# A change to a kernel

A Trainium2 kernel in raw Bass. Each change is traced through the code before it is run; then its result is given, and at the end why.

## The inputs

From the reference program:

~~~python
kernel_name = 'mk_xattn_ffn_d4_seqx_r8_3784f4'
~~~

The reference program's inputs, by name, type and shape:

~~~text
x: float32 [8, 256, 128]
ctx_1024: float32 [8, 512, 128]
fside_BxS2_0: float32 [8, 512]
mask_Bx1xSxS2_ik0: int32 [8, 1, 256, 512]
mask_BxS2_bf1: bool [8, 512]
L0_ffn_router_w: float32 [16, 128]
L0_ffn_router_b: float32 [16]
L0_ffn_w1: float32 [512, 128]
L0_ffn_b1: float32 [512]
L0_ffn_w2: float32 [128, 512]
L0_ffn_b2: float32 [128]
L1_xattn_Wv: float32 [128, 128]
L1_xattn_Wk: float32 [128, 128]
L1_xattn_Wq: float32 [128, 128]
L1_xattn_Wo: float32 [128, 128]
L1_xattn_bo: float32 [128]
L1_ffn_norm1_w: float32 [128]
L1_ffn_w1: float32 [512, 128]
L1_ffn_act_scale: float32 [1]
L1_ffn_act_bias: float32 [1]
L1_ffn_norm2_w: float32 [512]
L1_ffn_w2: float32 [128, 512]
L2_xattn_Wq: float32 [1024, 128]
L2_xattn_Wkv: float32 [2048, 128]
L2_xattn_Wout: float32 [128, 1024]
L2_xattn_b_out: float32 [128]
L2_ffn_wqkv: float32 [2, 128, 1536]
L2_ffn_q_scale: float32 [2, 64]
L2_ffn_k_scale: float32 [2, 64]
L2_ffn_wo: float32 [2, 512, 128]
L2_ffn_ln_g: float32 [2, 128]
L2_ffn_ln_b: float32 [2, 128]
L2_ffn_w1: float32 [2, 128, 682]
L2_ffn_b1: float32 [2, 682]
L2_ffn_w2: float32 [2, 341, 128]
L2_ffn_b2: float32 [2, 128]
L3_xattn_wq: float32 [128, 128]
L3_xattn_bq: float32 [128]
L3_xattn_wk: float32 [128, 128]
L3_xattn_bk: float32 [128]
L3_xattn_wv: float32 [128, 128]
L3_xattn_bv: float32 [128]
L3_xattn_wo: float32 [128, 128]
L3_xattn_bo: float32 [128]
L3_ffn_clip_x: float32 [1]
L3_ffn_clip_down: float32 [1]
L3_ffn_w_gate: float32 [352, 128]
L3_ffn_w_up: float32 [352, 128]
L3_ffn_w_down: float32 [128, 352]
~~~

## The kernel

This version passes the check below. Parts that the changes do not touch are left out, as marked.

~~~python
import numpy as np
import concourse.bass as bass
from concourse import mybir
from contextlib import ExitStack
F32 = mybir.dt.float32
BF16 = mybir.dt.bfloat16
I32 = mybir.dt.int32
U8 = mybir.dt.uint8
ACT = mybir.ActivationFunctionType
ALU = mybir.AluOpType
AX = mybir.AxisListType
P = 128
B = 8
D = 128
S = 256
# ... lines 16 to 27 left out
        self.before = 0
# ... lines 29 to 59 left out
class Machine:
    def __init__(self, nc, ctx, dram):
# ... lines 62 to 160 left out
        self.step = sig("step")
        self.act_step = sig("act_step")
# ... lines 163 to 165 left out
        self.consts = {}
def sbuf(m, ctx, name, shape, dt=F32):
    return ctx.enter_context(m.nc.sbuf_tensor(name, shape, dt))
def psum(m, ctx, name, shape, dt=F32):
    return ctx.enter_context(m.nc.psum_tensor(name, shape, dt))
# ... lines 171 to 175 left out
def load_constants(m, ctx):
    nc, d = m.nc, m.dram
    widths = dict(CONSTS)
    c = sbuf(m, ctx, "consts", [P, sum(widths.values())])
    m.consts_bf = sbuf(m, ctx, "consts_bf", [P, sum(widths[n] for n in CONSTS_BF)], BF16)
    at = at_bf = 0
    for name, w in CONSTS:
        m.consts[name] = c[:, at:at + w]
        if name == CONSTS_BF[0]:
            m.consts_source = c[:, at:at + m.consts_bf.shape[1]]
        if name in CONSTS_BF:
            m.consts[name + "_bf"] = m.consts_bf[:, at_bf:at_bf + w]
            at_bf += w
        at += w
    with nc.Block() as block:
        @block.sync
        def _(sp):
            sp.dma_start(m.x, d["x"].rearrange("(t p) d -> p t d", p=P)).then_inc(m.loaded.sem, 16)
            sp.dma_start(c[:, 0:FIRST_CONSTS], d["consts"][:, 0:FIRST_CONSTS]).then_inc(m.loaded.sem, 16)
            sp.dma_start(c[:, FIRST_CONSTS:], d["consts"][:, FIRST_CONSTS:]).then_inc(m.tables_loaded.sem, 16)
# ... lines 196 to 212 left out
class Norm:
# ... lines 214 to 243 left out
    def pool(self, pool, b):
        m, half = self.m, self.tiles // 2
        for w in range(2):
            pool.wait_ge(*m.var_eps.after(2 * b + w + 1))
            pool.tensor_tensor(self.rs[:, w * half:w * half + half], self.ve[:, w * half:w * half + half],
                               m.consts["minus_half"][:, 0:half], ALU.pow).then_inc(m.row_rstd.sem, 1)
# ... lines 250 to 253 left out
def l0_cross_attention(m):
    nc, d, x, k = m.nc, m.dram, m.x, m.consts
    with ExitStack() as ctx:
        sb = lambda name, shape, dt=F32: sbuf(m, ctx, f"{name}_l0x", shape, dt)
# ... lines 258 to 270 left out
        y_ps = [psum(m, ctx, f"y_ps{u}_l0x", [P, TPB * D]) for u in range(2)]
        with nc.Block() as block:
# ... lines 273 to 284 left out
                pool.memset(xnT[:, B * S:], 0.0).then_inc(m.zeroed.sem, 1)
                norm.pool(pool, 0)
            @block.vector
            def _(dve):
                norm.vector(dve, 0, 0, lambda j: x[:, j, :])
                def find_max(b, u, j):
                    dve.wait_ge(*m.scores_ready.after(TPB * b + j + 1))
                    dve.tensor_reduce(nmax[:, u, j:j + 1], s_ps[j][:], AX.X, ALU.max, negate=True).then_inc(m.max_ready.sem, 1)
                for j in range(TPB):
                    find_max(0, 0, j)
                with dve.Fori(0, PAIRS) as i:
                    for u in range(2):
                        b = 2 * i + u
                        for j in range(TPB):
                            dve.wait_ge(*m.turned.after(TPB * b + j + 1))
                            dve.tensor_copy(pT[j][:].rearrange("p c t -> p (c t)"), t_ps[j][:]).then_inc(m.turned_copied.sem, 1)
                            find_max(b + 1, 1 - u, j)
                        dve.wait_ge(*m.probs_ready.after(TPB * b + TPB))
                        dve.reciprocal(inv[:, u, :], sums[:, u, :]).then_inc(m.sums_inverted.sem, 1)
                        dve.wait_ge(*m.sums_inverted.after(b + 1))
                        dve.wait_ge(*m.pv_done.after(b + 1))
                        for j in range(TPB):
                            ins = dve.scalar_tensor_tensor(out=x[:, TPB * b + j, :], in0=y_ps[u][:, j * D:(j + 1) * D],
                                                           scalar=inv[:, u, j:j + 1], in1=x[:, TPB * b + j, :],
                                                           op0=ALU.mult, op1=ALU.add)
                        ins.then_inc(m.pv_copied.sem, 1)
                dve.wait_ge(*m.pv_copied.after(B))
            @block.scalar
            def _(act):
                turn_all(m, None, act, ring, first, None, xnT)
                def exponential(b, u, j):
                    act.wait_ge(*m.max_ready.after(TPB * b + j + 1))
                    act.activation(probs[j][:], s_ps[j][:], ACT.Exp, bias=nmax[:, u, j:j + 1],
                                   accum_out=sums[:, u, j:j + 1]).then_inc(m.probs_ready.sem, 1)
                act.wait_ge(*m.zeroed.after(1))
                for f in range(TURNS):
                    act.wait_ge(*ring.empty(*first(f)))
                for b in range(2):
                    act.activation(xs[b][:], xnT[:, b * S:(b + 1) * S], ACT.Copy).then_inc(m.h_moved.sem, 1)
                for j in range(TPB):
                    exponential(0, 0, j)
                with act.Fori(0, PAIRS) as i:
                    for u in range(2):
                        b = 2 * i + u
                        act.activation(xs[u][:], xnT[:, bass.ds((b + 2) * S, S)], ACT.Copy).then_inc(m.h_moved.sem, 1)
                        for j in range(TPB):
                            exponential(b + 1, 1 - u, j)
            @block.tensor
            def _(pe):
                turn_all(m, pe, None, ring, first, norm.xn[0], None)
                def scores(i, u, j):
                    b = 2 * i + u
                    if j == 0:
                        pe.wait_ge(*m.h_moved.after(b + 1))
                    pe.matmul(s_ps[j][:], xs[u][:, j * P:(j + 1) * P], ctxT[:, bass.ds(b * KV, KV)], start=True, stop=True)\
                        .then_inc(m.scores_ready.sem, 1)
                pe.wait_ge(*m.streamed[0].after(32))
                for j in range(TPB):
                    scores(0, 0, j)
                with pe.Fori(0, PAIRS) as i:
                    for u in range(2):
                        b = 2 * i + u
                        pe.wait_ge(*m.streamed[1 - u].after(32 * (i + u + 1)))
                        for j in range(TPB):
                            pe.wait_ge(*m.probs_ready.after(TPB * b + j + 1))
                            pe.wait_ge(*m.turned_copied.after(TPB * b + j - 1))
                            for c in range(CPB):
                                ins = pe.transpose(t_ps[j][:, c * P:(c + 1) * P], probs[j][:, c * P:(c + 1) * P], k["ident"])
                            ins.then_inc(m.turned.sem, 1)
                            scores(i + u, 1 - u, j)
                        pe.wait_ge(*m.pv_copied.after(b - 1))
                        for j in range(TPB):
                            pe.wait_ge(*m.turned_copied.after(TPB * b + j + 1))
                            for c in range(CPB):
                                ins = pe.matmul(y_ps[u][:, j * D:(j + 1) * D], pT[j][:, c, :], rows[:, bass.ds(CPB * b + c, 1), :],
                                                start=(c == 0), stop=(c == CPB - 1))
                        ins.then_inc(m.pv_done.sem, 1)
        norm.close(1)
        ring.close()
        for s, n in ((m.streamed[0], 32 * (PAIRS + 1)), (m.streamed[1], 32 * PAIRS), (m.zeroed, 1), (m.h_moved, B + 2),
# ... lines 365 to 370 stand in the diff
        if pe is not None:
            pe.wait_ge(*m.normed.after(4 * f + 4))
            pe.wait_ge(*ring.free(*at))
            for j in range(4):
                ins = pe.transpose(ring.bank(*at[1:])[:, j * P:(j + 1) * P], src[:, 4 * f + j, :], m.consts["ident"])
            ins.then_inc(ring.fills(*at[1:]), 1)
        if act is not None:
            act.wait_ge(*ring.full(*at))
            act.activation(dst[:, f * 512:(f + 1) * 512], ring.bank(*at[1:])[:], ACT.Copy).then_inc(ring.drains(*at[1:]), 1)
def l0_block_ffn(m):
    nc, d, x, k = m.nc, m.dram, m.x, m.consts
    pairs = m.first_pairs = FirstPairs(m)
    m.first_bits = FirstBits(m, pairs)
    keys = m.first_keys = FirstKeys(m, "l1x", biased=False)
    keys.takes(d["L1_xattn_Wk"])
    NB, TOP, HC = 16, 4, 4
    LOW, CHOSEN = -3.0e38, 3.0e38
    T, BT = B * S, 512
    STEPS, TS = T // BT, BT // P
    with ExitStack() as ctx:
        sb = lambda name, shape, dt=F32: sbuf(m, ctx, f"{name}_l0f", shape, dt)
        norm = Norm(m, ctx, NT, "l0f", buffers=1)
        router, router_b = sb("router", [P, NB]), sb("router_b", [P, NB])
        w1, b1 = sb("w1", [P, HC * P]), sb("b1", [P, HC])
        w2, b2 = sb("w2", [P, HC, D]), sb("b2", [P, 1])
        xnT = sb("xnT", [P, T])
        logits = sb("logits", [P, NT, NB + TOP])
        top = sb("top", [P, NT, 8])
        marked = sb("marked", [P, NT, NB + TOP])
        chosen, chosenT = sb("chosen", [P, NT, NB], BF16), sb("chosenT", [P, T], BF16)
        hT = sb("hT", [P, HC, T])
        yT = [sb(f"yT{u}", [P, BT]) for u in range(2)]
        TURNS = NT // 4
        LOGIT, HID = TURNS, 0
        CHOICE = STEPS * HC
        SPREAD = CHOICE + 2
        ring = Ring([psum(m, ctx, f"ring{n}_l0f", [P, BT]) for n in range(4)], m.filled, m.drained, HC // 2, lead=TURNS + 1)
        first = lambda f: (0, 0, f - ring.lead)
        yT_ps = [psum(m, ctx, f"yT_ps{u}_l0f", [P, BT]) for u in range(2)]
        y_ps = [psum(m, ctx, f"y_ps{u}_l0f", [P, BT]) for u in range(2)]
        assert STEPS == PAIRS
        with nc.Block() as block:
            @block.sync
            def _(sp):
                for dst, src in ((router[:], d["L0_ffn_router_w"]), (router_b[:], d["L0_ffn_router_b"][0].partition_broadcast(P)), (w1[:], d["L0_ffn_w1"]),
                                 (b2[:], d["L0_ffn_b2"].rearrange("o (p n) -> (o p) n", n=1)),
                                 (w2[:], d["L0_ffn_w2"].rearrange("(c p) d -> p c d", p=P))):
                    sp.dma_start(dst, src).then_inc(m.loaded.sem, 16)
                for c in range(HC):
                    sp.dma_start(b1[:, c:c + 1], d["L0_ffn_b1"][0, c * P:(c + 1) * P].rearrange("(p o) -> p o", o=1))\
                        .then_inc(m.loaded.sem, 16)
                keys.load(sp)
                keys.move(sp)
                sp.wait_ge(*m.loaded.after(16 * (5 + HC)))
            @block.gpsimd
            def _(pool):
                pool.memset(chosenT[:], 0.0).then_inc(m.zeroed.sem, 1)
                norm.pool(pool, 0)
                keys.gpsimd(pool)
            @block.vector
            def _(dve):
                norm.vector(dve, 0, 0, lambda j: x[:, j, :])
                dve.memset(logits[:, :, NB:], LOW).then_inc(m.step.sem, 1)
                at = first(LOGIT)
                dve.wait_ge(*ring.full(*at))
                dve.wait_ge(*m.loaded.after(16 * (5 + HC)))
                dve.tensor_tensor(logits[:, :, 0:NB], ring.bank(*at[1:])[:, 0:NT * NB].rearrange("p (t n) -> p t n", n=NB),
                                  router_b[:].unsqueeze(1).to_broadcast([P, NT, NB]), ALU.add)\
                    .then_inc(ring.drains(*at[1:]), 1)
                dve.wait_ge(*m.step.after(1))
                dve.wait_ge(*ring.empty(*at))
                dve.sem_inc(m.passed.sem, 1)
                for j in range(NT):
                    dve.max(top[:, j, :], logits[:, j, 0:NB]).then_inc(m.step.sem, 1)
                dve.wait_ge(*m.step.after(NT + 1))
                dve.tensor_copy(top[:, :, TOP:], logits[:, :, NB:]).then_inc(m.step.sem, 1)
                dve.wait_ge(*m.step.after(NT + 2))
                dve.sem_inc(m.passed.sem, 1)
                for j in range(NT):
                    dve.match_replace(marked[:, j, :], top[:, j, :], logits[:, j, :], CHOSEN).then_inc(m.step.sem, 1)
                dve.wait_ge(*m.step.after(2 * NT + 2))
                dve.tensor_scalar(chosen[:], marked[:, :, 0:NB], CHOSEN, None, ALU.is_equal).then_inc(m.mask_ready.sem, 1)
                for c in range(HC):
                    dve.wait_ge(*ring.empty(STEPS - 1, 0, HID + c))
                with dve.Fori(0, STEPS) as i:
                    for c in range(HC):
                        cols = hT[:, c, bass.ds(i * BT, BT)]
                        dve.wait_ge(*ring.full(i, 0, SPREAD + c))
                        dve.tensor_tensor(cols, ring.bank(0, SPREAD + c)[:], cols, ALU.mult).then_inc(ring.drains(0, SPREAD + c), 1)
                with dve.Fori(0, STEPS // 2) as i:
                    for u in range(2):
                        dve.wait_ge(*m.turned.after(2 * i + u + 1))
                        tiles = x[:, bass.ds(TS * (2 * i + u), TS), :]
                        dve.tensor_tensor(tiles, y_ps[u][:].rearrange("p (t d) -> p t d", d=D), tiles, ALU.add)\
                            .then_inc(m.x_updated.sem, 1)
                dve.wait_ge(*m.x_updated.after(STEPS))
            @block.scalar
            def _(act):
                turn_all(m, None, act, ring, first, None, xnT)
                keys.scalar(act, [t[:] for t in y_ps])
                act.wait_ge(*m.loaded.after(16 * (5 + HC)))
                with act.Fori(0, STEPS) as i:
                    for c in range(HC):
                        act.wait_ge(*ring.full(i, 0, HID + c))
                        act.activation(hT[:, c, bass.ds(i * BT, BT)], ring.bank(0, HID + c)[:], ACT.Relu, bias=b1[:, c:c + 1])\
                            .then_inc(ring.drains(0, HID + c), 1)
                act.wait_ge(*m.zeroed.after(1))
                for w in range(2):
                    act.wait_ge(*ring.full(0, 0, CHOICE + w))
                    act.activation(chosenT[0:NB, w * T // 2:(w + 1) * T // 2], ring.bank(0, CHOICE + w)[0:NB, :].bitcast(BF16), ACT.Copy)\
                        .then_inc(ring.drains(0, CHOICE + w), 1)
                with act.Fori(0, STEPS // 2) as i:
                    for u in range(2):
                        act.wait_ge(*m.pv_done.after(2 * i + u + 1))
# ... lines 485 to 490 stand in the diff
                at = first(LOGIT)
                pe.wait_ge(*ring.free(*at))
                for f in range(TURNS):
                    pe.wait_ge(*ring.empty(*first(f)))
                for j in range(NT):
                    out = ring.bank(*at[1:])[:, j * NB:(j + 1) * NB]
                    ins = pe.matmul(out, xnT[:, j * P:(j + 1) * P], router[:], start=True, stop=True)
                ins.then_inc(ring.fills(*at[1:]), 1)
                with pe.Fori(0, STEPS) as i:
                    for c in range(HC):
                        pe.wait_ge(*ring.free(i, 0, HID + c))
                        pe.matmul(ring.bank(0, HID + c)[:], w1[:, c * P:(c + 1) * P], xnT[:, bass.ds(i * BT, BT)], start=True, stop=True)\
                            .then_inc(ring.fills(0, HID + c), 1)
                pe.wait_ge(*m.mask_ready.after(1))
                for w in range(2):
                    at = (0, 0, CHOICE + w)
                    pe.wait_ge(*ring.free(*at))
                    bank = ring.bank(*at[1:])[:].bitcast(BF16)
                    for j in range(NT // 2):
                        ins = pe.transpose(bank[0:NB, j * P:(j + 1) * P], chosen[:, w * NT // 2 + j, :], k["ident_bf"])
                    ins.then_inc(ring.fills(*at[1:]), 1)
                for w in range(2):
                    pe.wait_ge(*ring.empty(0, 0, CHOICE + w))
                with pe.Fori(0, STEPS) as i:
                    for c in range(HC):
                        pe.wait_ge(*ring.free(i, 0, SPREAD + c))
                        pe.matmul(ring.bank(0, SPREAD + c)[:], k["spread4_bf"][:, c * P:(c + 1) * P], chosenT[:, bass.ds(i * BT, BT)],
                                  start=True, stop=True).then_inc(ring.fills(0, SPREAD + c), 1)
                with pe.Fori(0, STEPS // 2) as i:
                    for u in range(2):
                        for c in range(HC):
                            pe.wait_ge(*ring.empty(2 * i + u, 0, SPREAD + c))
                        for c in range(HC):
                            ins = pe.matmul(yT_ps[u][:], w2[:, c, :], hT[:, c, bass.ds((2 * i + u) * BT, BT)], start=(c == 0),
                                            stop=(c == HC - 1))
                        ins.then_inc(m.pv_done.sem, 1)
                    for u in range(2):
                        pe.wait_ge(*m.pv_copied.after(2 * i + u + 1))
                        pe.wait_ge(*m.x_updated.after(2 * i))
                        pe.wait_ge(*m.first_keys_copied.after(2))
                        for t in range(TS):
                            ins = pe.transpose(y_ps[u][:, t * D:(t + 1) * D], yT[u][:, t * P:(t + 1) * P], k["ident"])
                        ins.then_inc(m.turned.sem, 1)
        keys.close()
        norm.close(1)
        ring.close(2 + STEPS * HC)
        for s, n in ((m.loaded, 16 * (5 + HC)), (m.step, 2 * NT + 2), (m.zeroed, 1), (m.mask_ready, 1), (m.pv_done, STEPS), (m.pv_copied, STEPS),
                     (m.turned, STEPS), (m.x_updated, STEPS)):
            s.before += n
def split_parts(eng, step, at, src, dst, left, nothing, done):
    eng.tensor_tensor(dst(0), src, nothing, ALU.add).then_inc(step.sem, 1)
    eng.wait_ge(*step.after(at + 1))
    eng.tensor_tensor(left, src, dst(0), ALU.subtract).then_inc(step.sem, 1)
    eng.wait_ge(*step.after(at + 2))
    eng.tensor_tensor(dst(1), left, nothing, ALU.add).then_inc(step.sem, 1)
    eng.wait_ge(*step.after(at + 3))
    eng.tensor_tensor(dst(2), left, dst(1), ALU.subtract).then_inc(done.sem, 1)
class FirstKeys:
    STACK = [(0, 0, 0), (8, 0, 1), (16, 1, 0), (24, 1, 1), (32, 0, 2), (40, 2, 0)]
    def __init__(self, m, tag, biased):
        self.held = ExitStack()
        sb = lambda name, shape, dt=F32: sbuf(m, self.held, f"{name}_{tag}_first", shape, dt)
        self.m = m
        self.wk, self.bk, self.ctxT = sb("wk", [P, P]), sb("bk", [P, 1]), sb("ctxT", [P, 2 * KV])
        self.k_all, self.rest, self.zero = sb("k_all", [P, 2, KV]), sb("rest", [P, KV + S]), sb("zero", [P, KV])
        self.parts, self.parts_b1 = sb("parts", [P, 3, KV + S], BF16), sb("parts_b1", [P, 3, KV], BF16)
        self.split_of = [self.parts, self.parts_b1]
        self.kT = [sb(f"kT{b}", [P, HEADS // 2, KV], BF16) for b in range(2)]
        if biased:
            self.kb, self.kb_rest, self.kb_parts = sb("kb", [B, KV]), sb("kb_rest", [B, KV]), sb("kb_parts", [B, 3, KV], BF16)
            self.kb_rows = sb("kb_rows", [3 * B, KV], BF16)
        self.ones = sb("ones", [3, KV], BF16)
    def takes(self, wk, bk=None, key_bias=None):
        self.w, self.b, self.key_bias = wk, bk, key_bias
        self.loads = 32 + (16 if bk is not None else 0)
        self.moves = 16 * (2 * len(self.STACK) + (4 if key_bias is not None else 2))
        self.ones_row = 51 if key_bias is not None else 48
        m = self.m
        self.split = [m.first_keys_split.after(b + 1) for b in range(2)]
        self.all_split = self.split[1]
# ... lines 571 to 641 left out
def pair_attention(m, tag, wq, wk, wv, wo, bo, bq=None, bk=None, bv=None, mask=None, mask_t=None, key_bias=None, follow=None):
    nc, d, x, k = m.nc, m.dram, m.x, m.consts
    HD, PP = D // HEADS, HEADS // 2
    T = B * PP
# ... lines 646 to 672 left out
    with ExitStack() as ctx:
        sb = lambda name, shape, dt=F32: sbuf(m, ctx, f"{name}_{tag}", shape, dt)
# ... lines 675 to 729 left out
        with nc.Block() as block:
# ... lines 731 to 1043 left out
            def _(pe):
                def fill(job, b, half):
# ... lines 1046 to 1065 left out
                    if job == MX:
                        pe.wait_ge(*m.max_split.after(2 * b + half + 1))
                        for j in range(TPB):
                            ins = pe.matmul(misc[0:24, j * P:(j + 1) * P], mparts[:, j].rearrange("p w r n -> p (w r n)"), k["ident_bf"],
# ... lines 1070 to 1082 left out
                def mask_scores(t, j):
# ... lines 1084 to 1088 left out
                    for w in range(2):
                        pe.matmul(st_ps[j][:, w, :], k["ident_bf"], maskT_b[b % 2][:, 2 * j:2 * j + 2, :].rearrange("p c t -> p (c t)"),
# ... lines 1091 to 1173 left out
class FirstPairs:
    def __init__(self, m):
        self.held = ExitStack()
        sb = lambda name, shape, dt=F32: sbuf(m, self.held, f"{name}_l2x_first", shape, dt)
# ... lines 1178 to 1180 left out
    def extend(self):
        sb = lambda name, shape, dt=F32: sbuf(self.m, self.held, f"{name}_l2x_first", shape, dt)
# ... lines 1183 to 1204 left out
class FirstBits:
# ... lines 1206 to 1226 left out
    def power(self, pool, b):
        m, cols = self.m, slice(TPB * b, TPB * (b + 1))
        pool.wait_ge(*m.out_eps.after(b + 1))
        pool.tensor_tensor(self.rs[:, cols], self.ve[:, cols], m.consts["minus_half"][:, 0:TPB], ALU.pow).then_inc(m.out_rstd.sem, 1)
    def square_power(self, pool, b):
        m, cols = self.m, slice(TPB * b, TPB * (b + 1))
        pool.wait_ge(*m.bits_squares.after(b + 1))
        pool.tensor_tensor(self.rr[:, cols], self.ms[:, cols], m.consts["minus_half"][:, 0:TPB], ALU.pow).then_inc(m.bits_powers.sem, 1)
# ... lines 1235 to 1295 left out
class FirstLocal:
    SHIFT, TURN, QK, V = 0, 1, 2, 2 + 2 * TPB
    JOBS = V + TPB
    def __init__(self, m, pairs):
        NH, HD = 8, 64
        self.held = ExitStack()
        sb = lambda name, shape, dt=F32: sbuf(m, self.held, f"{name}_l2a_first", shape, dt)
# ... lines 1303 to 1320 left out
    def fill(self, pe, n, out, empty):
        m, k = self.m, self.m.consts
# ... lines 1323 to 1350 left out
    def power(self, pool, j):
        m, cols = self.m, slice(j * 2 * self.NH, (j + 1) * 2 * self.NH)
        pool.wait_ge(*m.local_squares_ready.after(j + 1))
        pool.tensor_tensor(self.rn[:, cols], self.ssc[:, cols], m.consts["minus_half"][:, 0:2 * self.NH], ALU.pow).then_inc(m.local_powers.sem, 1)
    def tables(self, dve):
        m, k, HD = self.m, self.m.consts, self.HD
# ... lines 1357 to 1398 left out
def wide_attention(m):
    nc, d, x, k = m.nc, m.dram, m.x, m.consts
# ... lines 1401 to 1423 left out
    before = [(XT, 0, 0), (Q, 0, 0)]
# ... lines 1425 to 1429 left out
    with ExitStack() as ctx:
        sb = lambda name, shape, dt=F32: sbuf(m, ctx, f"{name}_l2x", shape, dt)
# ... lines 1432 to 1449 left out
        inv_rest, nothing = sb("inv_rest", [P, TPB * HEADS]), sb("nothing", [P, TPB * HEADS])
# ... lines 1451 to 1459 left out
        bank = lambda job: ring[number[job] % RING]
# ... lines 1461 to 1473 left out
        with nc.Block() as block:
# ... lines 1475 to 1680 left out
            def _(pe):
                def fill(job):
# ... lines 1683 to 1728 left out
                    if f == SUMS:
                        for j in range(TPB):
                            ins = pe.matmul(out[0:3 * HEADS, j * P:(j + 1) * P], inv_parts[:, j].rearrange("p r h -> p (r h)"), k["ident_bf"],
# ... lines 1732 to 1795 left out
class FirstQuant:
    I, QMAX = 352, 127.0
    ROWS = [min(P, 352 - c * P) for c in range(-(-352 // P))]
    NC, LAST = len(ROWS), ROWS[-1]
    def __init__(self, m):
        local, NC, I = m.local, self.NC, self.I
# ... lines 1802 to 1809 left out
        def cut(*shape):
            size = int(np.prod(shape))
            piece = m.first_pairs.wq[:, at[0]:at[0] + size]
            at[0] += size
            return piece if len(shape) == 1 else piece.rearrange("p (a b) -> p a b", b=shape[-1])
# ... lines 1815 to 1827 left out
        m, x, step = self.m, self.m.x, self.m.quant_step
# ... lines 1829 to 1850 left out
    def weights(self, dve, part):
        m, w, wd, NC, LAST, QMAX = self.m, self.w, self.wd, self.NC, self.LAST, self.QMAX
        wscale, dscale = self.wscale, self.dscale
        rows = lambda n, c: w[0:self.ROWS[c], n, c, :]
        step = m.quant_step
# ... lines 1856 to 1890 left out
        if part == 7 + 2 * NC:
            dve.tensor_scalar(self.diag, m.consts["ident"], dscale, None, ALU.mult).then_inc(m.quant_ready.sem, 1)
    def power(self, pool, b):
        m, cols = self.m, slice(TPB * b, TPB * (b + 1))
        pool.wait_ge(*m.out_eps.after(b + 1))
        pool.tensor_tensor(self.rs[:, cols], self.ve[:, cols], m.consts["minus_half"][:, 0:TPB], ALU.pow).then_inc(m.out_rstd.sem, 1)
# ... lines 1897 to 1899 left out
        m, NC = self.m, self.NC
# ... lines 1901 to 1908 left out
def l1_bit_ffn(m):
    nc, d, x, k = m.nc, m.dram, m.x, m.consts
# ... lines 1911 to 1913 left out
    TS = NT // STEPS
# ... lines 1915 to 1917 left out
    with ExitStack() as ctx:
        sb = lambda name, shape, dt=F32: sbuf(m, ctx, f"{name}_l1f", shape, dt)
# ... lines 1920 to 1931 left out
        y_ps = psum(m, ctx, "y_ps_l1f", [P, TS * D])
# ... lines 1933 to 1941 left out
        with nc.Block() as block:
# ... lines 1943 to 1961 left out
            def _(dve):
# ... lines 1963 to 1989 left out
                def add_output(i):
                    dve.wait_ge(*m.pv_done.after(i + 1))
                    dve.wait_ge(*m.scales_ready.after(2 + i + 1))
                    for j in range(TS):
                        t = TS * i + j
                        ins = dve.scalar_tensor_tensor(out=x[:, t, :], in0=y_ps[:, j * D:(j + 1) * D], scalar=cc[:, t:t + 1], in1=x[:, t, :],
# ... lines 1996 to 2082 left out
            def _(pe):
                def turn_inputs(f):
# ... lines 2085 to 2087 left out
                    for j in range(TS):
                        ins = pe.transpose(t_ps[f % 2][:].bitcast(BF16)[:, j * P:(j + 1) * P], bits.xq[:, TS * f + j, :], k["ident_bf"])
# ... lines 2090 to 2106 left out
                def turn_hidden(i):
                    pe.wait_ge(*m.hidden_quantised.after(i + 1))
                    for u in range(2):
                        pe.wait_ge(*m.turned_copied.after(2 * i + u + 3))
                        for j in range(2):
                            for c in range(HC):
                                ins = pe.transpose(t_ps[u][:].bitcast(BF16)[:, (j * HC + c) * P:(j * HC + c + 1) * P],
                                                   hq[:, TS * i + 2 * u + j, c * P:(c + 1) * P], k["ident_bf"])
                        ins.then_inc(m.turned.sem, 1)
                def output(i):
                    if i:
                        pe.wait_ge(*m.x_updated.after(i))
                    for u in range(2):
                        pe.wait_ge(*m.turned_copied.after(4 + 2 * i + u + 1))
                        for j in range(2):
                            t = 2 * u + j
                            for c in range(HC):
                                ins = pe.matmul(y_ps[:, t * D:(t + 1) * D], hqT[:, TS * i + t, c * P:(c + 1) * P],
# ... lines 2125 to 2158 left out
def shift_tokens(m, pe, dve, act, ring, first, hb):
    x, k = m.x, m.consts
# ... lines 2161 to 2165 left out
        bank = ring.bank(*at[1:])[:].rearrange("p (t e) -> p t e", e=half)
# ... lines 2167 to 2174 left out
def local_attention(m, layer):
    nc, d, x, k = m.nc, m.dram, m.x, m.consts
# ... lines 2177 to 2202 left out
    with ExitStack() as ctx:
        sb = lambda name, shape, dt=F32: sbuf(m, ctx, f"{name}_l2a{layer}", shape, dt)
# ... lines 2205 to 2215 left out
        inv, inv_rest, nothing = [sb(n, [P, TPB * NH]) for n in ("inv", "inv_rest", "nothing")]
# ... lines 2217 to 2242 left out
        with nc.Block() as block:
# ... lines 2244 to 2466 left out
            def _(pe):
                def fill(i, u, f, at, prepares=None, unused=False):
# ... lines 2469 to 2494 left out
                    elif f == SUMS:
                        pe.wait_ge(*m.inv_split.after(b + 1))
                        pe.wait_ge(*ring.free(*at))
                        for j in range(TPB):
                            ins = pe.matmul(bank[0:3 * HEADS, j * P:(j + 1) * P], inv_parts[:, j].rearrange("p r h -> p (r h)"), k["ident_bf"],
# ... lines 2500 to 2592 left out
def gelu_ffn(m, layer, total=None):
    nc, d, x, k = m.nc, m.dram, m.x, m.consts
# ... lines 2595 to 2600 left out
    NC = len(ROWS)
    T, BT = B * S, 512
    NB, TB = T // BT, BT // P
    RING = 4
    half = D // 2
    with ExitStack() as ctx:
        sb = lambda name, shape, dt=F32: sbuf(m, ctx, f"{name}_l2f{layer}", shape, dt)
# ... lines 2608 to 2617 left out
        gate = sb("gate", [P, NC, BT])
        prod = sb("prod", [P, NC, T])
        ring = [psum(m, ctx, f"ring{n}_l2f{layer}", [P, BT]) for n in range(RING)]
        turn_ps = [psum(m, ctx, f"turn_ps{u}_l2f{layer}", [P, BT]) for u in range(2)]
        y_ps = [psum(m, ctx, f"y_ps{u}_l2f{layer}", [P, BT]) for u in range(2)]
# ... lines 2623 to 2631 left out
        bank = lambda n: ring[n % RING]
# ... lines 2633 to 2638 left out
        cols = lambda i: slice(BT * i, BT * (i + 1))
        with nc.Block() as block:
# ... lines 2641 to 2668 left out
            def _(dve):
# ... lines 2670 to 2693 left out
                def add_output(i):
                    dve.wait_ge(*m.bias_added.after(i + 1))
                    dve.wait_ge(*m.pv_done.after(i + 1))
                    dve.tensor_tensor(x[:, tiles(i), :], y_ps[i % 2][:].rearrange("p (t d) -> p t d", d=D), x[:, tiles(i), :], ALU.add)\
# ... lines 2698 to 2736 left out
            def _(act):
# ... lines 2738 to 2760 left out
                for i in range(NB):
# ... lines 2762 to 2769 left out
                    if keys and i == 0:
                        keys.scalar(act, [t[:] for t in y_ps])
            @block.tensor
            def _(pe):
# ... lines 2774 to 2788 left out
                def output(i):
# ... lines 2790 to 2797 left out
                    for t in range(TB):
                        for c, r in enumerate(ROWS):
                            ins = pe.matmul(y_ps[i % 2][:, t * D:(t + 1) * D], prod[0:r, c, (TB * i + t) * P:(TB * i + t + 1) * P], w2[0:r, c, :],
# ... lines 2801 to 2815 left out
                for i in range(NB):
# ... lines 2817 to 2824 left out
                    if keys and i == 0:
                        keys.tensor(pe, [t[:] for t in y_ps])
# ... lines 2827 to 2848 left out
def l3_quantised_ffn(m):
    nc, d, x, k = m.nc, m.dram, m.x, m.consts
    quant = m.first_quant
    I, ROWS, NC, LAST, QMAX = quant.I, quant.ROWS, quant.NC, quant.LAST, quant.QMAX
    T, BT = B * S, 512
    NB, TB = T // BT, BT // P
    with ExitStack() as ctx:
        sb = lambda name, shape, dt=F32: sbuf(m, ctx, f"{name}_l3f", shape, dt)
# ... lines 2857 to 2863 left out
        gate = [sb(f"gate{c}", [P, BT]) for c in range(NC)]
        hT, hq = sb("hT", [P, NB, NC, BT]), sb("hq", [P, NB, NC, BT], BF16)
        part = [sb(f"part{u}", [P, TB, D]) for u in range(2)]
        g_ps = [psum(m, ctx, f"g_ps{c}_l3f", [P, BT]) for c in range(NC)]
        u_ps = [psum(m, ctx, f"u_ps{c}_l3f", [P, BT]) for c in range(NC)]
        y_ps = [psum(m, ctx, f"y_ps{u}_l3f", [P, BT]) for u in range(2)]
        w_bank, wd_bank, d_bank, max_banks = g_ps[0], g_ps[1], g_ps[2], (y_ps[1], y_ps[0])
        SCALED = 10
        with nc.Block() as block:
# ... lines 2873 to 2881 left out
            def _(dve):
# ... lines 2883 to 2902 left out
                def hidden(n):
                    for c, r in enumerate(ROWS):
                        dve.wait_ge(*m.gate_ready.after(NC * n + c + 1))
                        dve.scalar_tensor_tensor(out=hT[0:r, n, c, :], in0=u_ps[c][0:r, :], scalar=hscale[0:r, 1, c:c + 1],
# ... lines 2907 to 2916 left out
                def add_output(n):
# ... lines 2918 to 2921 left out
                    dve.tensor_tensor(part[u][:], y_ps[u][:].rearrange("p (t d) -> p t d", d=D),
# ... lines 2923 to 2926 left out
                find_scale(0, quant.peaks, 0)
                dve.tensor_scalar(hscale[:], wscale, scale[:, 0:1], None, ALU.mult).then_inc(m.scales_ready.sem, 1)
                quantise(0)
                quantise(1)
                dve.wait_ge(*m.scales_ready.after(1))
                dve.wait_ge(*m.zeroed.after(1))
                for n in range(NB):
                    hidden(n)
                    if n + 2 < NB:
                        quantise(n + 2)
                    block_peak(n)
                dve.wait_ge(*m.hidden_clipped.after(NB))
                find_scale(1, tops[:], SCALED)
                dve.tensor_scalar(dB[:], d_bank[:, 0:D], scale[:, 1:2], None, ALU.mult).then_inc(m.step.sem, 1)
                for n in range(NB - 1):
                    round_hidden(n)
                dve.wait_ge(*m.step.after(SCALED + 3))
                add_output(0)
                round_hidden(NB - 1)
                for n in range(1, NB):
                    add_output(n)
                dve.wait_ge(*m.x_updated.after(NB))
            @block.scalar
            def _(act):
                act.activation(sig[:], quant.clips, ACT.Sigmoid).then_inc(m.act_step.sem, 1)
                act.activation(hT[LAST:P, :, NC - 1, :], k["ones"][LAST:P, 0:1].unsqueeze(1).to_broadcast([P - LAST, NB, BT]), ACT.Copy, scale=0.0)\
                    .then_inc(m.zeroed.sem, 1)
                act.wait_ge(*m.turned.after(1))
                act.activation(wT[:].rearrange("p n i -> p (n i)"), w_bank[:, 0:I].bitcast(BF16), ACT.Copy)\
                    .then_inc(m.turned_copied.sem, 1)
                act.wait_ge(*m.turned.after(2))
                low = (NC - 1) * D
                act.activation(wdT[:, 0:NC - 1, :].rearrange("p c d -> p (c d)"), wd_bank[:, 0:low // 2].bitcast(BF16), ACT.Copy)\
                    .then_inc(m.turned_copied.sem, 1)
                act.activation(wdT[0:LAST, NC - 1, :], wd_bank[0:LAST, low // 2:(low + D) // 2].bitcast(BF16), ACT.Copy)\
                    .then_inc(m.turned_copied.sem, 1)
                act.activation(warm[:], quant.clips, ACT.Silu).then_inc(m.act_step.sem, 1)
                def copy_turned(n):
                    act.wait_ge(*m.x_turned.after(n + 1))
                    act.activation(xqT[:, n * BT:(n + 1) * BT], y_ps[n % 2][:, 0:BT // 2].bitcast(BF16), ACT.Copy)\
                        .then_inc(m.turned_copied.sem, 1)
                copy_turned(0)
                copy_turned(1)
                act.wait_ge(*m.scales_ready.after(1))
                for n in range(NB):
                    for c, r in enumerate(ROWS):
                        act.wait_ge(*m.scores_ready.after(NC * n + c + 1))
                        if n:
                            act.wait_ge(*m.hidden_ready.after(NC * (n - 1) + c + 1))
                        act.activation(gate[c][0:r, :], g_ps[c][0:r, :], ACT.Silu, scale=hscale[0:r, 0, c:c + 1])\
                            .then_inc(m.gate_ready.sem, 1)
                    if n + 2 < NB:
                        copy_turned(n + 2)
                for n in range(NB):
                    act.wait_ge(*m.hidden_rounded.after(n + 1))
                    act.activation(hq[:, n].rearrange("p c t -> p (c t)"), hT[:, n].rearrange("p c t -> p (c t)"), ACT.Copy, bias=-MAGIC)\
                        .then_inc(m.hidden_quantised.sem, 1)
            @block.tensor
            def _(pe):
                bank = w_bank[:, 0:I].bitcast(BF16)
                for n in range(2):
                    for c, r in enumerate(ROWS):
                        ins = pe.transpose(bank[:, n * I + c * P:n * I + c * P + r], quant.wq[0:r, n, c, :], k["ident_bf"][0:r, 0:r])
                ins.then_inc(m.turned.sem, 1)
                bank = wd_bank[:, 0:NC * D // 2].bitcast(BF16)
                for c, r in enumerate(ROWS):
                    ins = pe.transpose(bank[0:r, c * D:(c + 1) * D], quant.wdq[:, c * P:c * P + r], k["ident_bf"])
                ins.then_inc(m.turned.sem, 1)
                def spread_max(n):
                    pe.wait_ge(*m.row_max.after(n + 1))
                    pe.transpose(max_banks[n][0:1, 0:P], top[:, n:n + 1], k["ident"]).then_inc(m.max_turned.sem, 1)
                    pe.wait_ge(*m.max_found.after(n + 1))
                    pe.matmul(max_banks[n][:, P:P + 1], k["ones"][0:1, :], peak[0:1, n:n + 1], start=True, stop=True)\
                        .then_inc(m.max_spread.sem, 1)
                def turn(n):
                    pe.wait_ge(*m.x_quantised.after(n + 1))
                    if n >= 2:
                        pe.wait_ge(*m.turned_copied.after(3 + n - 1))
                    bank = y_ps[n % 2][:, 0:BT // 2].bitcast(BF16)
                    for j in range(TB):
# ... lines 3007 to 3012 stand in the diff
                    pe.wait_ge(*m.turned_copied.after(3 + n + 1))
                    for c, r in enumerate(ROWS):
                        if n:
                            pe.wait_ge(*m.hidden_ready.after(NC * (n - 1) + c + 1))
                        cols = slice(n * BT, (n + 1) * BT)
                        pe.matmul(g_ps[c][0:r, :], wT[:, 0, c * P:c * P + r], xqT[:, cols], start=True, stop=True)
# ... lines 3019 to 3029 stand in the diff
                    if n >= 2:
                        pe.wait_ge(*m.pv_copied.after(n - 1))
                    for t in range(TB):
                        for c, r in enumerate(ROWS):
                            ins = pe.matmul(y_ps[u][:, t * D:(t + 1) * D], hq[0:r, n, c, t * P:(t + 1) * P],
                                            wdT[0:r, c, :], start=(c == 0), stop=(c == NC - 1))
                    ins.then_inc(m.pv_done.sem, 1)
        for s, n in ((m.loaded, 16 * NB), (m.step, SCALED + 3), (m.act_step, 2), (m.zeroed, 1), (m.turned, 2), (m.turned_copied, 3 + NB),
                     (m.row_max, 2), (m.max_turned, 2), (m.max_found, 2), (m.max_spread, 2), (m.x_quantised, NB),
                     (m.x_turned, NB), (m.scales_ready, 1), (m.scores_ready, NC * NB), (m.gate_ready, NC * NB), (m.hidden_ready, NC * NB),
                     (m.hidden_clipped, 2 * NB), (m.hidden_rounded, NB), (m.hidden_quantised, NB), (m.pv_done, NB), (m.pv_copied, NB),
                     (m.x_updated, NB)):
            s.before += n
    m.local.held.close()
    m.first_pairs.held.close()
PHASES = [l0_cross_attention, convert_constants, l0_block_ffn, l1_cross_attention, l1_bit_ffn, wide_attention,
          l2_local_transformer, l3_cross_attention, l3_quantised_ffn]
def program(nc, dram, out):
    with ExitStack() as ctx:
        m = Machine(nc, ctx, dram)
        load_constants(m, ctx)
        m.out = out
        for phase in PHASES:
            phase(m)
def shape_constants():
    f = np.float32
    c = {}
    c["ident"] = np.eye(P, dtype=f)
    c["ones"] = np.ones((P, P), f)
    c["shift"] = np.eye(P, k=1, dtype=f)
    last = np.zeros((P, P), f)
    last[P - 1, 0] = 1
    c["last"] = last
    for name, per in (("spread4", 4), ("spread2", 2)):
        groups = HEADS // per
        s = np.zeros((P, groups, P), f)
        for g in range(groups):
            for r in range(P):
                for part in range(3):
                    s[HEADS * part + per * g + r // (P // per), g, r] = 1
        c[name] = s.reshape(P, groups * P)
    c["minus_half"] = np.full((P, 64), -0.5, f)
    half = np.arange(0, 64, 2, dtype=f)
    inv_freq = (f(1.0) / f(10000.0) ** (half / f(64))).astype(f)
    t = np.arange(S, dtype=f)
    freqs = (t[:, None] * inv_freq[None, :]).astype(f)
    freqs = np.concatenate([freqs, freqs], -1)
    base = ((half + f(0.4 * 64)) / f(1.4 * 64)).astype(f)
    power = ((t - S // 2) / f(32)).astype(f)
    scale = (base[None, :] ** power[:, None]).astype(f)
    scale = np.concatenate([scale, scale], -1)
    sign = np.concatenate([-np.ones(32, f), np.ones(32, f)])
    tables = {"rot_qa": 8 * np.cos(freqs) * scale, "rot_qb": 8 * np.sin(freqs) * scale * sign,
              "rot_ka": np.cos(freqs) / scale, "rot_kb": np.sin(freqs) / scale * sign}
    for name, v in tables.items():
        c[name] = v.astype(f).reshape(TPB, P, 64).transpose(1, 0, 2).reshape(P, TPB * 64)
    i = np.arange(P)[:, None]
    band = []
    for q0, k0, n in ((0, 0, P), (P, 0, 2 * P)):
        q, j = q0 + i, k0 + np.arange(n)[None, :]
        band.append(np.where((q < j) | (q > j + 64), -1e30, 0.0))
    c["band"] = np.concatenate(band, 1)
    return np.concatenate([c[n] for n, _ in CONSTS], 1).astype(f)
def lay_out(inputs):
    i = {n: np.asarray(v) for n, v in inputs.items()}
    a = {}
    a["x"] = i["x"].reshape(B * S, D)
    ctx = np.concatenate([i["ctx_1024"], np.zeros((AHEAD, KV, D), np.float32)]).reshape(-1, D)
    a["ctx"] = ctx
    a["ctxT"] = ctx.T
    a["mask"] = i["mask_Bx1xSxS2_ik0"].reshape(-1, KV)
    a["mask_t"] = i["mask_Bx1xSxS2_ik0"][:, 0].transpose(0, 2, 1).reshape(-1, S)
    a["key_mask"] = i["mask_BxS2_bf1"].view(np.uint8).reshape(1, B * KV)
    a["time_bias"] = i["fside_BxS2_0"]
    by_parity = np.arange(D).reshape(HEADS // 2, 2, D // HEADS).transpose(1, 2, 0).reshape(-1)
    for n, v in i.items():
        if n[0] != "L":
            continue
        if n in ("L0_ffn_router_w", "L0_ffn_w1", "L0_ffn_w2", "L1_xattn_Wv", "L1_xattn_Wk", "L1_xattn_Wq", "L1_xattn_Wo",
                 "L1_ffn_w1", "L1_ffn_w2", "L2_xattn_Wq", "L2_xattn_Wout"):
# ... lines 3110 to 3118 left out
    a["consts"] = shape_constants()
    return {n: np.ascontiguousarray(v) for n, v in a.items()}
def kernel(**inputs):
# ... lines 3122 to 3125 left out
    dram = {n: nc.dram_tensor(f"in_{n}", v.shape, mybir.dt.from_np(v.dtype), kind="ExternalInput").ap()
# ... lines 3127 to 3131 left out
~~~

## The check

Each version is built for the chip and then run in the instruction-level simulator with its race detector on. The run must end, and the outputs must be finite and agree with the reference within bounds. A version can fail by a data race, a semaphore race, a deadlock, NaN or inf, wrong values, a read of memory that it has not written, or a refusal by the build. The simulator fills memory that was never written with NaN and refuses most reads of bytes that still belong to an earlier tile. The race detector takes semaphore waits and drains, with what follows from them, as order. Queue order serves between TensorE's matmuls and transposes, except in the row-tile case below; on another engine it does not order a compute instruction's write after an earlier compute instruction's read, whatever the distance. It also counts as data races, when nothing orders them, two engines on one PSUM bank and 32-partition quadrant, reads included; two matmuls from different row tiles of one tiling mode into one bank and quadrant; and two Pool instructions in which different Q7 cores both read or both write the same 16 partitions, the cores being counted from each operand's start partition. A wait on an engine's compute instruction covers its earlier compute instructions. Most reads of SBUF or PSUM bytes last written under another tensor's name are refused, padding included.

## Change 1, to the kernel above

~~~diff
--- before.py
+++ after.py
@@ -365,6 +365,10 @@
                      (m.scores_ready, NT + TPB), (m.max_ready, NT + TPB), (m.probs_ready, NT + TPB), (m.turned, NT),
                      (m.turned_copied, NT), (m.sums_inverted, B), (m.pv_done, B), (m.pv_copied, B)):
             s.before += n
+def stay_awake(m, pe, out, n):
+    k = m.consts
+    for i in range(n):
+        pe.matmul(out, k["ident_bf"], k["spread4_bf"][:, 0:out.shape[1]], start=(i == 0), stop=(i == n - 1))
 def turn_all(m, pe, act, ring, first, src, dst, at0=0):
     for f in range(NT // 4):
         at = first(at0 + f)
@@ -485,6 +489,7 @@
                         act.activation(yT[u][:], yT_ps[u][:], ACT.Identity, bias=b2[:, 0:1]).then_inc(m.pv_copied.sem, 1)
             @block.tensor
             def _(pe):
+                stay_awake(m, pe, y_ps[1][:], 11)
                 turn_all(m, pe, None, ring, first, norm.xn[0], None)
                 keys.tensor(pe, [t[:] for t in y_ps])
                 pe.wait_ge(*m.loaded.after(16 * (5 + HC)))
@@ -3007,6 +3012,7 @@
                         ins = pe.transpose(bank[:, j * P:(j + 1) * P], xq[:, TB * n + j, :], k["ident_bf"])
                     ins.then_inc(m.x_turned.sem, 1)
                 spread_max(0)
+                stay_awake(m, pe, u_ps[NC - 1][:], 4)
                 turn(0)
                 turn(1)
                 for n in range(NB):
@@ -3019,11 +3025,15 @@
                         pe.matmul(u_ps[c][0:r, :], wT[:, 1, c * P:c * P + r], xqT[:, cols], start=True, stop=True)\
                             .then_inc(m.scores_ready.sem, 1)
                     if n + 2 < NB:
+                        stay_awake(m, pe, y_ps[n % 2][:, BT // 2:BT], 12)
                         turn(n + 2)
+                stay_awake(m, pe, y_ps[0][:, BT // 2:BT], 14)
                 pe.wait_ge(*m.hidden_ready.after(NC * NB))
                 pe.matmul(d_bank[:, 0:D], k["ones"], quant.diag, start=True, stop=True)
                 pe.wait_ge(*m.turned_copied.after(3 + NB))
+                stay_awake(m, pe, y_ps[0][:, BT // 2:BT], 10)
                 spread_max(1)
+                stay_awake(m, pe, y_ps[0][:, BT // 2:BT], 20)
                 for n in range(NB):
                     u = n % 2
                     pe.wait_ge(*m.hidden_quantised.after(n + 1))
~~~

### Trace

1. The hunks, in order.
 - New helper `stay_awake`: n matmuls into one `out`, with operands `ident_bf` and `spread4_bf`. It waits on nothing and increments nothing.
 - `l0_block_ffn`: 11 matmuls into `y_ps[1]` (512 columns), first on PE.
 - `l3_quantised_ffn`: 4 into `u_ps[NC - 1]` after `spread_max(0)`.
 - Same phase: 12 into `y_ps[n % 2][:, 256:512]` before `turn(n + 2)`, then 14, 10 and 20 into `y_ps[0][:, 256:512]`. The 20 follow `spread_max(1)`.

2. Are the operands legal? `shape_constants` gives spread4 a width of `groups * P`. The block FFN slices it to `(c + 1) * P` with c up to 3, and the ones row of 48 equals 3·16, so HEADS is 16, groups is 4 and the width is 512. Slices 0:512 and 0:256 both fit. Both operands are bf16 in SBUF and the output is fp32 within one 2 KiB bank. `convert_constants` precedes `l0_block_ffn` in `PHASES`; its body is left out, but the passing spread matmuls name `spread4_bf` with no wait on a conversion inside this phase. The values are 0 and 1, hence finite.

3. Does the l0 call meet another user of `y_ps[1]`? The later writers are `keys.tensor` and the final transposes, on the same PE queue; the Trainium skill's PSUM page states that matmuls start and complete in program order. The other engine known to use the bank here is ACT, in `keys.scalar(act, [t[:] for t in y_ps])`, whose body is left out and which consumes what `keys.tensor` makes later. DVE touches `y_ps` only after `m.turned`. Nothing printed conflicts.

4. Does the call into `u_ps[2]` conflict? `w_bank`, `wd_bank` and `d_bank` are `g_ps[0..2]`, and the maxima use `y_ps`. The first real matmul on `u_ps[2]` has `start=True` and covers 96 rows; DVE reads only `[0:r]` in `hidden`, which follows the scores. It closes by PE order.

5. Loop calls, NB = 4. At n = 0 the target is `y_ps[0]`. ACT reads its columns 0:256 in `copy_turned(0)`, and `pe.wait_ge(*m.turned_copied.after(3 + n + 1))`, value 4, was passed earlier in the trip. At n = 1 the target is `y_ps[1]`; the same wait is 5, so `copy_turned(1)` is over. The first scale's DVE read of that bank precedes `quantise(1)`, on which `turn(1)` waited through `x_quantised`. At n = 2 and 3 there is no call. The `start=True` clears bits in the bank, yet the following transposes are 2-byte and never accumulate. Closed.

6. The 14 and the 10. `copy_turned(2)` was the last ACT read of `y_ps[0]`, and trip n = 2 waited for 6. The first output matmul on `y_ps[0]` lies later on PE. `spread_max(1)` also lies later, so no maximum is in the bank yet. Both calls close.

7. The 20 after `spread_max(1)`. `max_banks` is `(y_ps[1], y_ps[0])`, so n = 1 uses `y_ps[0]`. The helper's transpose goes to `[0:1, 0:128]`; PE waits `max_found.after(2)`; then a matmul writes `max_banks[n][:, P:P + 1]`, column 128 on all partitions, and increments `max_spread`. Who reads column 128, and can PE be writing the bank meanwhile?

8. The body of `find_scale` is left out. The ACT body is printed through and never takes `max_spread`, and GpSimd cannot access PSUM. So the reader is DVE, in `find_scale(1, tops[:], SCALED)`, after `max_spread` reaches 2. On PE the 20 matmuls come directly after that matmul, with no wait between. Before the change PE's next write of `y_ps[0]` stood behind `hidden_quantised.after(1)`, which follows `round_hidden(0)` and so follows the scale. That wait now stands after the 20 matmuls and cannot protect them.

9. Do separate columns help? The stay-awake output is 256:512 and the read is column 128, but the Trainium skill's PSUM page says that a TensorE write and a VectorE read in one bank and quadrant collide even at disjoint columns. Both cover all four quadrants. The DVE read waits only for the spread matmul, not for the 20, and the 20 do not wait for the read. Nothing orders the pair.

10. Weighing: no new wait appears, so no new deadlock; the values written are not read by anyone. The one fault is the unordered PE write against the DVE read in bank `y_ps[0]`, present on every schedule. The forecast is a data race, a PSUM bank conflict, in the last FFN.

Verdict before the run: it fails with a data race (chance of passing: 4 in 100).

### Result

The version failed with a data race.

~~~text
PsumBankConflict: PSUM bank conflict (core 0): DVE READ(y_ps0_l3f) and the earlier PE WRITE(y_ps0_l3f) both use PSUM bank 6, partitions 0-31, and nothing orders them: the earlier instruction is PE instruction #7727 and engine DVE is only synchronized with PE instructions through #7707.
Prior Instruction I-22014 :  PE Matmult out=[dt.float32@y_ps0_l3f_set+256:[[512, 128], [1, 256]]] in=[dt.bfloat16@consts_bf_set+128:[[1664, 128], [1, 256]], dt.bfloat16@consts_bf_set:[[1664, 128], [1, 128]]] start_tensor_calc=False stop_tensor_calc=True tile_size=(128, 128) tile_position=(0, 0) 
Current Instruction I-21765 : DVE TensorScalarPtr wait:S[act_step]>=3 out=[dt.float32@scale_l3f_set+1:[[2, 128], [1, 1]]] in=[dt.float32@y_ps0_l3f_set+128:[[512, 128], [1, 1]], dt.float32@sig_l3f_set+1:[[2, 128], [1, 1]], 0.007874015748031496] op0=AluOpType.mult reverse0=False op1=AluOpType.mult reverse1=False apply_transpose=False is_tensor_scalar_addr=False is_scalar_tensor_tensor=False is_tensor_tensor_scan=False negate_second_output=False  update:S[step]++1
~~~

## Trying a fix

Steps 7 to 9 found it: PE #7707 fits the spread matmul, #7727 the last of the 20, its output at y_ps0_l3f+256; DVE reads +128 in bank 6. The 20 need a bank without readers; `u_ps[NC - 1]` is idle after `hidden_ready.after(NC * NB)`, and needs no new wait.

~~~diff
--- before.py
+++ after.py
@@ -3034,5 +3034,5 @@
                 stay_awake(m, pe, y_ps[0][:, BT // 2:BT], 10)
                 spread_max(1)
-                stay_awake(m, pe, y_ps[0][:, BT // 2:BT], 20)
+                stay_awake(m, pe, u_ps[NC - 1][:, 0:BT // 2], 20)
                 for n in range(NB):
                     u = n % 2
~~~

DVE reads `u_ps` only in `hidden`, as far as printed, and PE has waited for all 12 `hidden_ready` increments, so no reader is left in the new bank while `y_ps[0]` stays quiet for the scale read. Counts, tiles and space are unchanged. The remaining risk is a left-out reader of `u_ps[2]` or a later conflict that this one hid; both look small. Chance of passing: 95 in 100.

The patched version passed the check.

The run confirms that the 20 matmuls into `u_ps[NC - 1]` meet no unordered access; the patched version was not run on a chip. The patch cures the fault: the filler stays at its place and width, with no added wait, and nothing of the change is given up. That no left-out line reads `u_ps[2]` at that point was a guess; the check raised nothing against it.

## Why change 1 failed

The deciding rule is on the Trainium skill's PSUM page: a TensorE write and a VectorE read of one bank and quadrant need an order, even at disjoint columns. Before the change PE's next write stood behind `hidden_quantised.after(1)`, hence behind `round_hidden(0)`, which follows `find_scale(1, tops[:], SCALED)` on DVE. The page reports error 1004 and wrong read data, so a chip would be exposed to harm when the two overlap.

The trace in hindsight. Steps 7 to 9 decided it and hold. Step 8 inferred the DVE reader with the body of `find_scale` left out; the message confirms it.

Step 2 is false in its derivation, "the ones row of 48 equals 3·16": 48 is the end of `STACK`, 40 + 8, six entries of 8. Its 16 heads still hold: the message's `consts_bf` row of 1664 is consistent with 128 + 512 + 1024. Steps 3 and 5 leaned on the left-out bodies of `keys.scalar`, the first scale and `quantise`; the patched version, which keeps those calls, raised nothing there in the simulator.

To carry over. When filler matmuls are added on PE, check every other engine still due to read or write the target bank in the quadrants that the filler writes, whatever the columns, and whether the PE wait that used to guard the bank's next write now comes after the filler.
